# Start-up reordered around batch 0: casts shared with ScalarE, cross-attention preparation moved into the score loop, and TensorE kept busy while the stacks fill

A Trainium2 kernel in raw Bass, reviewed for correctness before it was run.

## The reference

~~~python
import numpy as np
import jax
import jax.numpy as jnp
def _softmax(x, axis=-1):
    return jax.nn.softmax(x, axis=axis)
def _gelu(x):
    return jax.nn.gelu(x, approximate=True)
def _silu(x):
    return jax.nn.silu(x)
def _sigmoid(x):
    return jax.nn.sigmoid(x)
def _layernorm(x, axis=-1, eps=1e-05):
    m = jnp.mean(x, axis=axis, keepdims=True)
    v = jnp.var(x, axis=axis, keepdims=True)
    return (x - m) / jnp.sqrt(v + eps)
def _scatter_add(tgt, idx, src, axis=0):
    return tgt.at[idx].add(src)
def _segment_sum(src, seg, n):
    return jax.ops.segment_sum(src, seg, n)
kernel_name = 'mk_decoder_preln_d1_seqx_r8_bef544'
def setup_inputs(seed: int=0):
    np.random.seed(seed)
    _w = jnp.asarray
    def _rec_inputs():
        import jax
        import jax.numpy as jnp
        _rk = jax.random.key(seed)
        x = -0.0005207 + 1.001 * jax.random.normal(jax.random.fold_in(_rk, 1), (4, 256, 128), jnp.float32)
        _lenS = 256 - jax.random.randint(jax.random.fold_in(_rk, 7), (4,), 0, max(1, 256 // 4) + 1, jnp.int32)
        _lenS2 = 256 - jax.random.randint(jax.random.fold_in(_rk, 8), (4,), 0, max(1, 256 // 4) + 1, jnp.int32)
        _ctx_1024P = jax.random.normal(jax.random.fold_in(_rk, 11), (4, 16, 128), jnp.float32)
        _ctx_1024c = jax.random.dirichlet(jax.random.fold_in(_rk, 511), 0.3 * jnp.ones((16,), jnp.float32), (4, 256))
        _ctx_1024t = jnp.einsum('bsk,bkd->bsd', _ctx_1024c, _ctx_1024P)
        _ctx_1024t = _ctx_1024t * jax.lax.rsqrt(jnp.mean(jnp.square(_ctx_1024t)) + 1e-12) * 0.953939
        ctx_1024 = -1.39393e-06 + 0.999914 * (_ctx_1024t + 0.3 * jax.random.normal(jax.random.fold_in(_rk, 611), (4, 256, 128), jnp.float32))
        return (x, ctx_1024)
    x, ctx_1024 = _rec_inputs()
    def _L0_attn_setup():
        import math
        import jax, jax.numpy as jnp
        import numpy as np
        B, S, H = (2, 256, 128)
        NH = 16
        HD = H // NH
        THETA = 10000.0
        def _rope_cache(seq_len, head_dim, theta):
            inv_freq = 1.0 / theta ** (jnp.arange(0, head_dim, 2, dtype=jnp.float32) / head_dim)
            pos = jnp.arange(seq_len, dtype=jnp.float32)
            freqs = jnp.outer(pos, inv_freq)
            emb = jnp.concatenate([freqs, freqs], -1)
            return (jnp.cos(emb), jnp.sin(emb))
        def _apply_rotary(x, cos, sin):
            d = x.shape[-1] // 2
            x1, x2 = (x[..., :d], x[..., d:])
            rotated = jnp.concatenate([-x2, x1], -1)
            return x * cos + rotated * sin
        key = jax.random.key(seed)
        ks = jax.random.split(key, 5)
        scale = 1.0 / math.sqrt(H)
        return {'x': jax.random.normal(ks[0], (B, S, H), jnp.float32), 'Wq': jax.random.normal(ks[1], (H, H), jnp.float32) * scale, 'Wk': jax.random.normal(ks[2], (H, H), jnp.float32) * scale, 'Wv': jax.random.normal(ks[3], (H, H), jnp.float32) * scale, 'Wo': jax.random.normal(ks[4], (H, H), jnp.float32) * scale}
    _L0_attn_all = _L0_attn_setup()
    _L0_attn_in = {k: v for k, v in _L0_attn_all.items() if k in ('Wq', 'Wk', 'Wv', 'Wo')}
    del _L0_attn_all
    def _L0_xattn_setup():
        import jax, jax.numpy as jnp
        import numpy as np
        DIM = 128
        HEADS = 16
        HEAD_DIM = DIM // HEADS
        SCALE = HEAD_DIM ** (-0.5)
        key = jax.random.key(seed)
        ks = jax.random.split(key, 6)
        B, Nq, Nkv = (2, 128, 256)
        s = DIM ** (-0.5)
        return {'x': jax.random.normal(ks[0], (B, Nq, DIM), jnp.float32), 'mem': jax.random.normal(ks[1], (B, Nkv, DIM), jnp.float32), 'W_kv': jax.random.normal(ks[2], (DIM, 2 * DIM), jnp.float32) * s, 'W_q': jax.random.normal(ks[3], (DIM, DIM), jnp.float32) * s, 'W_proj': jax.random.normal(ks[4], (DIM, DIM), jnp.float32) * s, 'b_proj': jax.random.normal(ks[5], (DIM,), jnp.float32) * 0.01}
    _L0_xattn_all = _L0_xattn_setup()
    _L0_xattn_in = {k: v for k, v in _L0_xattn_all.items() if k in ('W_kv', 'W_q', 'W_proj', 'b_proj')}
    del _L0_xattn_all
    def _L0_ffn_setup():
        import jax, jax.numpy as jnp
        import numpy as np
        B, T, H = (8, 256, 128)
        F = 512
        E = 8
        TOP_K = 2
        key = jax.random.key(seed)
        ks = jax.random.split(key, 6)
        s_h = 1.0 / np.sqrt(H)
        s_f = 1.0 / np.sqrt(F)
        return {'hidden_states': jax.random.normal(ks[0], (B, T, H), dtype=jnp.float32), 'gate_w': jax.random.uniform(ks[1], (H, E), minval=-s_h, maxval=s_h, dtype=jnp.float32), 'w1': jax.random.uniform(ks[2], (E, H, F), minval=-s_h, maxval=s_h, dtype=jnp.float32), 'b1': jax.random.uniform(ks[3], (E, F), minval=-s_h, maxval=s_h, dtype=jnp.float32), 'w2': jax.random.uniform(ks[4], (E, F, H), minval=-s_f, maxval=s_f, dtype=jnp.float32), 'b2': jax.random.uniform(ks[5], (E, H), minval=-s_f, maxval=s_f, dtype=jnp.float32)}
    _L0_ffn_all = _L0_ffn_setup()
    _L0_ffn_in = {k: v for k, v in _L0_ffn_all.items() if k in ('gate_w', 'w1', 'b1', 'w2', 'b2')}
    del _L0_ffn_all
    return {'x': x, 'ctx_1024': ctx_1024, 'L0_attn_Wq': _L0_attn_in['Wq'], 'L0_attn_Wk': _L0_attn_in['Wk'], 'L0_attn_Wv': _L0_attn_in['Wv'], 'L0_attn_Wo': _L0_attn_in['Wo'], 'L0_xattn_W_kv': _L0_xattn_in['W_kv'], 'L0_xattn_W_q': _L0_xattn_in['W_q'], 'L0_xattn_W_proj': _L0_xattn_in['W_proj'], 'L0_xattn_b_proj': _L0_xattn_in['b_proj'], 'L0_ffn_gate_w': _L0_ffn_in['gate_w'], 'L0_ffn_w1': _L0_ffn_in['w1'], 'L0_ffn_b1': _L0_ffn_in['b1'], 'L0_ffn_w2': _L0_ffn_in['w2'], 'L0_ffn_b2': _L0_ffn_in['b2']}
def reference(x, ctx_1024, L0_attn_Wq, L0_attn_Wk, L0_attn_Wv, L0_attn_Wo, L0_xattn_W_kv, L0_xattn_W_q, L0_xattn_W_proj, L0_xattn_b_proj, L0_ffn_gate_w, L0_ffn_w1, L0_ffn_b1, L0_ffn_w2, L0_ffn_b2):
    import jax
    import jax.numpy as jnp
    def _L0_attn_ref(x, Wq, Wk, Wv, Wo):
        import math
        import jax, jax.numpy as jnp
        import numpy as np
        B, S, H = (2, 256, 128)
        NH = 16
        HD = H // NH
        THETA = 10000.0
        def _rope_cache(seq_len, head_dim, theta):
            inv_freq = 1.0 / theta ** (jnp.arange(0, head_dim, 2, dtype=jnp.float32) / head_dim)
            pos = jnp.arange(seq_len, dtype=jnp.float32)
            freqs = jnp.outer(pos, inv_freq)
            emb = jnp.concatenate([freqs, freqs], -1)
            return (jnp.cos(emb), jnp.sin(emb))
        def _apply_rotary(x, cos, sin):
            d = x.shape[-1] // 2
            x1, x2 = (x[..., :d], x[..., d:])
            rotated = jnp.concatenate([-x2, x1], -1)
            return x * cos + rotated * sin
        b, s, h = x.shape
        q = (x @ Wq.T).reshape(b, s, NH, HD).transpose(0, 2, 1, 3)
        k = (x @ Wk.T).reshape(b, s, NH, HD).transpose(0, 2, 1, 3)
        v = (x @ Wv.T).reshape(b, s, NH, HD).transpose(0, 2, 1, 3)
        cos, sin = _rope_cache(s, HD, THETA)
        q = _apply_rotary(q, cos, sin)
        k = _apply_rotary(k, cos, sin)
        scale = 1.0 / math.sqrt(HD)
        attn = jnp.einsum('bhqd,bhkd->bhqk', q, k) * scale
        causal = jnp.triu(jnp.ones((s, s), dtype=bool), k=1)
        attn = jnp.where(causal, -jnp.inf, attn)
        attn = jax.nn.softmax(attn, axis=-1)
        out = jnp.einsum('bhqk,bhkd->bhqd', attn, v)
        out = out.transpose(0, 2, 1, 3).reshape(b, s, h)
        return out @ Wo.T
    def _L0_xattn_ref(x, mem, W_kv, W_q, W_proj, b_proj):
        import jax, jax.numpy as jnp
        import numpy as np
        DIM = 128
        HEADS = 16
        HEAD_DIM = DIM // HEADS
        SCALE = HEAD_DIM ** (-0.5)
        B, Nkv, C = mem.shape
        Nq = x.shape[1]
        kv = (mem @ W_kv).reshape(B, Nkv, 2, HEADS, HEAD_DIM)
        k = kv[:, :, 0].transpose(0, 2, 1, 3)
        v = kv[:, :, 1].transpose(0, 2, 1, 3)
        q = (x @ W_q).reshape(B, Nq, HEADS, HEAD_DIM).transpose(0, 2, 1, 3)
        attn = jnp.einsum('bhqd,bhkd->bhqk', q, k) * SCALE
        attn = jax.nn.softmax(attn, axis=-1)
        out = jnp.einsum('bhqk,bhkd->bhqd', attn, v)
        out = out.transpose(0, 2, 1, 3).reshape(B, Nq, C)
        return out @ W_proj + b_proj
    def _L0_ffn_ref(hidden_states, gate_w, w1, b1, w2, b2):
        import jax, jax.numpy as jnp
        import numpy as np
        B, T, H = (8, 256, 128)
        F = 512
        E = 8
        TOP_K = 2
        b, t, h = hidden_states.shape
        seq_rep = hidden_states.mean(axis=1)
        router_logits = seq_rep @ gate_w
        probs = jax.nn.softmax(router_logits.astype(jnp.float32), axis=-1)
        top_w, top_i = jax.lax.top_k(probs, TOP_K)
        top_w = top_w / top_w.sum(axis=-1, keepdims=True)
        top_w = top_w.astype(hidden_states.dtype)
        combine = jnp.zeros((b, E), dtype=hidden_states.dtype)
        combine = combine.at[jnp.arange(b)[:, None], top_i].set(top_w)
        out = jnp.zeros_like(hidden_states)
        for e in range(E):
            hmid = jax.nn.gelu(jnp.einsum('bth,hf->btf', hidden_states, w1[e]) + b1[e], approximate=False)
            y = jnp.einsum('btf,fh->bth', hmid, w2[e]) + b2[e]
            out = out + combine[:, e][:, None, None] * y
        return out
    x = x + _L0_attn_ref(_layernorm(x, axis=-1), L0_attn_Wq, L0_attn_Wk, L0_attn_Wv, L0_attn_Wo)
    x = x + _L0_xattn_ref(_layernorm(x, axis=-1), ctx_1024, L0_xattn_W_kv, L0_xattn_W_q, L0_xattn_W_proj, L0_xattn_b_proj)
    x = x + _L0_ffn_ref(_layernorm(x, axis=-1), L0_ffn_gate_w, L0_ffn_w1, L0_ffn_b1, L0_ffn_w2, L0_ffn_b2)
    return x
_drawn_inputs = setup_inputs
def setup_inputs(seed=0):
    import zlib
    import numpy as np
    out = dict(_drawn_inputs(seed))
    spreads = {}
    factors = {'L0_xattn_b_proj': 5.532, 'L0_ffn_b1': 4.914, 'L0_ffn_b2': 3.775}
    for name, (base, spread) in spreads.items():
        noise = np.random.default_rng([zlib.crc32(name.encode()), seed]).standard_normal(out[name].shape)
        drawn = base * np.exp(spread * noise) if base else spread * noise
        out[name] = jnp.asarray(drawn.astype(out[name].dtype))
    for name, factor in factors.items():
        out[name] = (out[name] * factor).astype(out[name].dtype)
    return out
~~~

## The kernel before

This version passed the check below.

Parts that the change does not touch are left out, as marked.

~~~python
from contextlib import ExitStack
import concourse.bass as bass
from concourse import mybir
ALU = mybir.AluOpType
ACT = mybir.ActivationFunctionType
AX_X = mybir.AxisListType.X
F32 = mybir.dt.float32
BF16 = mybir.dt.bfloat16
U32 = mybir.dt.uint32
NB, S, D = 4, 256, 128
P = 128
NT = S // P
NH, HD = 16, 8
NG, GH = 4, 4
NE, TOPK, FF = 8, 2, 512
NC = FF // P
NPART = 3
BLOCK = NPART * HD
ROWS = NPART * BLOCK
NFILL = NPART * NPART
MAXROW = ROWS
VW = 32
VC = HD + 1
SCALE = float(HD) ** -0.5
EPS = 1e-5
NHID = 4
UP_EARLY = 8
MASKED = -2.0 ** 100
FFN_STEPS = ((-11, "u0"), (-10, "u1"), (-9, "u2"), (-8, "u3"), (-4, "u4"), (-3, "u5"), (-2, "u6"), (-1, "u7"),
             (1, "g0 g1"), (2, "d0 g2 d1"), (3, "d2 g3"), (4, "g4 g5 d3 d4"), (5, "s0 g6 g7 d5"), (6, "u8 d6"),
             (8, "d7 u9 d8"), (9, "s1 u10 d9 u11 d10 d11 s2"),
             (10, "u12 u13 d12 u14 d13 u15 d14 d15 s3"))
LAG = 11
NJOB = 2 * NB
GRP_UNITS = (3, 4)
def plan():
    extra = {}
    def put(half, *step):
        extra.setdefault(half, []).append(step)
    start = [("ln_stats", 0, 0), ("ln_apply", 0, 0), ("ln_turn", 0, 0), ("ln_stats", 0, 1), ("ln_apply", 0, 1),
             ("qk_self", 0, 0), ("ln_turn", 0, 1), ("constants", 0, 0), ("ln_stats", 0, 2), ("ln_stats", 0, 3),
             ("qk_self", 0, 1), ("ctx_turn", 1, 0), ("ctx_turn", 1, 1), ("k_cross", 1, 0), ("ctx_turn", 1, 2),
             ("k_cross", 1, 1), ("ctx_turn", 1, 3), ("stack_fill", 0, 0), ("v_self", 0, 0),
             ("k_cross", 1, 2), ("v_cross", 1, 0), ("k_cross", 1, 3), ("v_cross", 1, 1), ("ln_apply", 0, 2),
             ("ln_apply", 0, 3), ("stack_fill", 0, 1), ("v_cross", 1, 2), ("v_cross", 1, 3),
             ("ln_turn", 0, 2), ("ln_turn", 0, 3), ("stack_write_k", 1, 0), ("stack_write_k", 1, 1),
             ("stack_write_k", 1, 2), ("stack_write_k", 1, 3)]
    for b in (2, 3):
        n = 8 * b - 16
        put(n + 1, "qk_self", 0, b)
        put(n + 9, "stack_write", 0, b)
        put(n + 10, "stack_read", 0, b)
    for b in range(1, NB):
        put(8 * b + 1, "v_self", 0, b)
    for j in range(NJOB):
        s, b = divmod(j, NB)
        n = 2 * NG * j
        put(n + 2 * NG, "max_rows", s, b)
        m = n + LAG + 10
        put(m, "o_turn", s, b)
        put(m + 1, "o_back", s, b)
        put(m + 2, "o_proj", s, b)
        put(m + 2, "ln_stats", s + 1, b)
        put(m + 3, "ln_apply", s + 1, b)
        put(m + 4, "ln_turn", s + 1, b)
        if s == 0:
            put(m, "stack_read_k", 1, b)
            put(m + 5, "q_cross", 1, b)
            put(m + 5, "stack_fill", 1, b)
        else:
            put(m + 5, "route_mean", 2, b)
            put(m + 6, "route", 2, b)
            put(m + 7, "route_pick", 2, b)
    last = 2 * NG * NJOB + LAG
    for half, names in FFN_STEPS:
        for name in names.split():
            q = int(name[1:])
            b, r = divmod(q, 2 * TOPK)
            if name[0] == "s":
                put(last + half, "moe_out", 0, q)
                continue
            kind = {"u": "moe_up", "g": "moe_gelu", "d": "moe_down"}[name[0]]
            put(last + half, kind, r // 2, b, r % 2)
    order = list(start)
    for half in range(last + 24):
        units = []
        for kind, m in (("scores_max", half), ("scores_exp", half - LAG)):
            n, h = divmod(m, 2)
            if 0 <= n < NJOB * NG:
                s, b = divmod(n // NG, NB)
                units += [(u - 2 * h, (kind, s, b, n % NG, u)) for u in range(2 * h, min(2 * h + 2, GRP_UNITS[s]))]
        order += [step for _, step in sorted(units, key=lambda unit: unit[0])]
        n, h = divmod(half - LAG - 2, 2)
        if 0 <= n < NJOB * NG:
# ... lines 95 to 124 left out
def build(nc, x, ctx_in, w_self, w_cross, b_proj, rope, gate_w, w1_biases, w2, out):
    steps, a_total, b_total = plan()
    use = {(st["kind"], st["s"], st["b"]): st["misc"] for st in steps if st["misc"]}
    scratch = nc.dram_tensor("scratch", [2, NB, 2, NPART, P, S], BF16).ap()
    with ExitStack() as ctx:
        def sb(name, shape, dt=F32):
            return ctx.enter_context(nc.sbuf_tensor(name, shape, dt))
        def sem(name):
            return ctx.enter_context(nc.semaphore(name))
# ... lines 134 to 159 left out
        parts = hid[:, 0:3].rearrange("p n c t -> p (n c t)").bitcast(BF16).rearrange(
            "p (b w i t) -> p b w i t", b=NB, w=2, i=NPART)
        parts_ctx = sb("parts_ctx", [P, NB, NPART, S], BF16)
        stackQ = sb("stackQ", [MAXROW + 2, NB, NH, S], BF16)
        stackK = sb("stackK", [MAXROW + 2, NB, NH, S], BF16)
        ones16 = sb("ones16", [P, S], BF16)
        V = sb("V", [P, 2, NB, NT, NH, VC])
        negmax = sb("negmax", [P, NB, NH, NT])
        maxT = sb("maxT", [NT * NH, NB, 2, P], BF16)
        E = sb("E", [P, 3, GH, NT, S])
# ... lines 170 to 177 left out
        NW = 6
        w1s = sb("w1s", [P, NW, FF + NC])
        w2s = sb("w2s", [P, NW, NC, D])
        psA = ctx.enter_context(nc.psum_tensor("psA", [P, 2, 512], F32))
        psB = ctx.enter_context(nc.psum_tensor("psB", [P, 2, 512], F32))
        psV = ctx.enter_context(nc.psum_tensor("psV", [P, 2, 512], F32))
        psM = ctx.enter_context(nc.psum_tensor("psM", [P, 2, 512], F32))
        def up_bank(q):
            if q < UP_EARLY:
                return psA[:, q % 2]
            return (psA[:, 0], psA[:, 1], psB[:, 0], psB[:, 1])[(q - UP_EARLY) % 4]
        def sum_bank(b):
            return psV[:, b % 2]
        x_in, ctx_loaded = sems("x_in"), sem("ctx_loaded")
        wQK_in, wVO_in, wC_in, rope_in = sem("wQK_in"), sem("wVO_in"), sem("wC_in"), sem("rope_in")
        gate_in, bproj_in = sem("gate_in"), sem("bproj_in")
        ident_set, consts, v_init, v_zeroed = sem("ident_set"), sem("consts"), sem("v_init"), sem("v_zeroed")
        ones16_set, ones_in = sem("ones16_set"), sem("ones_in")
        misc_full, misc_taken = sems("misc_full", 2), sems("misc_taken", 2)
        var_ready, rstd_ready, xn_ready = sem("var_ready"), sem("rstd_ready"), sem("xn_ready")
        parts_k_self, parts_q_self = sems("parts_k_self"), sems("parts_q_self")
        scr_k_self, scr_q_self = sems("scr_k_self"), sems("scr_q_self")
        parts_k, parts_q, scr_k = sems("parts_k"), sems("parts_q"), sems("scr_k")
        rope_first, qk_full = sem("rope_first"), sem("qk_full")
        q_in, k_in, maxrow_in = sems("q_in"), sems("k_in"), sems("maxrow_in")
        a_full, a_taken = sem("a_full"), sem("a_taken")
        b_full, b_taken = sem("b_full"), sem("b_taken")
        v_full, v_taken = sem("v_full"), sem("v_taken")
        probs_ready = sem("probs_ready")
        seqrep, bias_added = sem("seqrep"), sem("bias_added")
        chosen, weights_ready = sem("chosen"), sem("weights_ready")
        b2_in, bias2_added = sems("b2_in"), sem("bias2_added")
        w1_in, w2_in, w2_scaled = sems("w1_in", NW), sems("w2_in", NW), sem("w2_scaled")
        up_full, gelu_done, down_done = sem("up_full"), sem("gelu_done"), sem("down_done")
        up_taken, y_taken = sem("up_taken"), sem("y_taken")
        stored = sem("stored")
        dve_own, pool_own = sem("dve_own"), sem("pool_own")
        block = ctx.enter_context(nc.Block())
        @block.sync
        def _(sp):
            for b in range(NB):
                sp.dma_start(res[:, b], x[b].rearrange("(t p) d -> p t d", p=P)).then_inc(x_in[b], 16)
                if b == 0:
                    sp.dma_start(wQK[:, :, :], w_self[:, 0:2, :]).then_inc(wQK_in, 16)
                    sp.dma_start(rope_sb[:, :, :], rope).then_inc(rope_in, 16)
            sp.dma_start(ctx_tok[:, :, :, :],
# ... lines 224 to 227 left out
            sp.dma_start(bproj[:, :], b_proj.partition_broadcast(P)).then_inc(bproj_in, 16)
            def write_parts(s, b, which, src, done):
                sp.dma_start(scratch[s, b, which].rearrange("i p t -> p i t"), src).then_inc(done, 16)
            def read_q(s, b):
                src = scratch[s, b, 0]
                thrice = bass.AP(src.tensor, src.offset, [[NH * S, NPART * HD], [0, NPART], [1, NH * S]])
                sp.dma_start(stackQ[0:ROWS, b], thrice).then_inc(q_in[b], 16)
            def fill_k(b, i, r, ready):
                sp.wait_ge(ready, r + 1)
                sp.dma_start(stackK[i * BLOCK + r:(i + 1) * BLOCK:NPART, b], parts[:, b, 1, r]).then_inc(k_in[b], 16)
            def fill_q(b, i, r, ready):
                sp.wait_ge(ready, i + 1)
                sp.dma_start(stackQ[i * BLOCK + r:(i + 1) * BLOCK:NPART, b], parts[:, b, 0, i]).then_inc(q_in[b], 16)
            def read_k(s, b):
                src = scratch[s, b, 1]
                by_part = bass.AP(src.tensor, src.offset, [[NH * S, HD], [P * S, NPART], [1, NH * S]])
                for i in range(NPART):
                    r = i * NPART * HD
                    sp.dma_start(stackK[r:r + NPART * HD, b], by_part).then_inc(k_in[b], 16)
            sp.wait_ge(ones16_set, 1)
            for i in range(2):
                half = ones16[i * P // 2:(i + 1) * P // 2, :]
                sp.dma_start(stackK[MAXROW + i:MAXROW + i + 1].rearrange("o b h t -> o (b h) t"),
                             half).then_inc(ones_in, 16)
            for st in steps:
                kind, s, b = st["kind"], st["s"], st["b"]
# ... lines 254 to 261 left out
                if kind == "stack_write" and s == 0:
                    sp.wait_ge(parts_k_self[b], NPART)
                    write_parts(0, b, 1, parts[:, b, 1], scr_k_self[b])
                    sp.wait_ge(parts_q_self[b], NPART)
                    write_parts(0, b, 0, parts[:, b, 0], scr_q_self[b])
                if kind == "stack_read" and s == 0:
# ... lines 268 to 271 left out
                if kind == "stack_write_k":
                    sp.wait_ge(parts_k[b], NPART)
                    write_parts(s, b, 1, parts_ctx[:, b], scr_k[b])
                if kind == "stack_read_k":
# ... lines 276 to 278 left out
                if kind == "max_rows":
                    sp.wait_ge(misc_taken[st["misc"][0][0]], st["misc"][0][1])
                    for i in range(2):
                        sp.dma_start(stackQ[MAXROW + i:MAXROW + i + 1, b].rearrange("o h (t q) -> o (h t) q", t=NT),
# ... lines 283 to 306 left out
        def _(pool):
            own = [0]
            def then(ins):
                own[0] += 1
                ins.then_inc(pool_own, 1)
                pool.wait_ge(pool_own, own[0])
            def split(src, dst, ready):
                pool.tensor_copy(dst[:, 0], src).then_inc(ready, 1)
                pool.wait_ge(ready, 1)
                then(pool.tensor_tensor(src, src, dst[:, 0], ALU.subtract))
                pool.tensor_copy(dst[:, 1], src).then_inc(ready, 1)
                pool.wait_ge(ready, 2)
                pool.tensor_tensor(dst[:, 2], src, dst[:, 1], ALU.subtract).then_inc(ready, 1)
            def constants():
                pool.memset(euler[:, :], 2.718281828459045).then_inc(consts, 1)
                then(pool.memset(ident16[:, :], 0.0))
                pool.affine_select(out=ident16[:, :], in_=ident16[:, :], compare_op=ALU.not_equal, fill=1.0, base=0,
                                   pattern=[[-1, P]], channel_multiplier=1).then_inc(consts, 1)
                for m, sign in ((mask16, 1), (mask16T, -1)):
                    then(pool.memset(m[:, :, :], 0.0))
                    pool.affine_select(out=m[:, :, :], in_=m[:, :, :], compare_op=ALU.is_ge, fill=MASKED, base=0,
                                       pattern=[[0, GH], [-sign, P]], channel_multiplier=sign).then_inc(consts, 1)
            then(pool.memset(neg_half[:, :], -0.5))
            then(pool.memset(ident[:, :], 0.0))
# ... lines 331 to 333 left out
            pool.memset(V[:, :, :, :, :, HD:VC].rearrange("p w b t h o -> p (w b t) (h o)"), 1.0).then_inc(v_init, 1)
            pool.memset(ones[:, :], 1.0).then_inc(consts, 1)
            def rsqrt_var(n, b):
                pool.wait_ge(var_ready, n + 1)
                then(pool.tensor_scalar(rstd[:, b, :], mv[:, b, :, 1], EPS, None, ALU.add))
                pool.tensor_tensor(rstd[:, b, :], rstd[:, b, :], neg_half[:, :], ALU.pow).then_inc(rstd_ready, 1)
                pool.wait_ge(rstd_ready, n + 1)
            for st in steps:
                kind, s, b, g, misc = st["kind"], st["s"], st["b"], st["g"], st["misc"]
                if kind == "ln_stats":
                    rsqrt_var(st["norm"], b)
                if kind == "constants":
                    constants()
                if kind == "qk_self" and b >= 2:
                    for bank, k in misc:
                        pool.wait_ge(misc_taken[bank], k)
                    for w, ready in ((1, parts_k_self[b]), (0, parts_q_self[b])):
                        cs, sn = rot[:, b % 2, 0, w], rot[:, b % 2, 1, w]
                        then(pool.tensor_tensor(cs, cs, sn, ALU.add))
                        split(cs, parts[:, b, w], ready)
                if kind == "q_cross":
                    if b == 0:
                        pool.wait_ge(bproj_in, 16)
                    pool.wait_ge(xn_ready, NB + b + 1)
                    pool.tensor_tensor(res[:, b], res[:, b],
                                       bproj[:, :].rearrange("p (o d) -> p o d", o=1).to_broadcast([P, NT, D]),
                                       ALU.add).then_inc(bias_added, 1)
                if kind == "k_cross":
                    bank, k = misc[0]
                    pool.wait_ge(misc_taken[bank], k)
                    split(kc[:, b], parts_ctx[:, b], parts_k[b])
                if kind == "route":
                    bank, k = misc[0]
                    pool.wait_ge(misc_taken[bank], k)
                    pool.tensor_tensor(small[:, b, 1, 0:1], euler[:, 0:1], small[:, b, 0, 0:1],
                                       ALU.pow).then_inc(probs_ready, 1)
                if kind == "moe_up" and s == 0 and g == 0:
                    pool.wait_ge(weights_ready, b + 1)
                    pool.wait_ge(b2_in[b], 16 * TOPK)
                    for k in range(TOPK):
                        then(pool.tensor_scalar(b2all[:, k], b2all[:, k], small[:, b, 6, k:k + 1], None, ALU.mult))
                    then(pool.tensor_tensor(b2all[:, 0], b2all[:, 0], b2all[:, 1], ALU.add))
                    both = b2all[:, 0:1, :].to_broadcast([P, NT, D])
                    pool.tensor_tensor(res[:, b], res[:, b], both, ALU.add).then_inc(bias2_added, 1)
        @block.vector
        def _(dve):
            own = [0]
            def then(ins):
                own[0] += 1
                ins.then_inc(dve_own, 1)
                dve.wait_ge(dve_own, own[0])
            def split(src, dst, ready):
                dve.tensor_copy(dst[:, 0], src).then_inc(ready, 1)
                dve.wait_ge(ready, 1)
                then(dve.tensor_tensor(src, src, dst[:, 0], ALU.subtract))
                dve.tensor_copy(dst[:, 1], src).then_inc(ready, 1)
                dve.wait_ge(ready, 2)
                dve.tensor_tensor(dst[:, 2], src, dst[:, 1], ALU.subtract).then_inc(ready, 1)
            def rope_terms(bank, out, sem_done):
                h = P // 2
# ... lines 394 to 400 left out
            for st in steps:
                kind, s, b, g, misc, unit = st["kind"], st["s"], st["b"], st["g"], st["misc"], st["unit"]
                job = s * NB + b
                if kind == "ln_stats":
                    if s == 0:
                        dve.wait_ge(x_in[b], 16)
                    for t in range(NT):
                        last = dve.bn_stats(stats[:, b, t, :], res[:, b, t, :])
                        if t == NT - 1:
                            then(last)
                    for t in range(NT):
                        last = dve.bn_aggr(mv[:, b, t, :], stats[:, b, t, :])
                    last.then_inc(var_ready, 1)
                if kind == "ln_apply":
                    dve.wait_ge(rstd_ready, st["norm"] + 1)
                    for t in range(NT):
                        last = dve.tensor_scalar(xn[:, b, t, :], res[:, b, t, :], mv[:, b, t, 0:1], rstd[:, b, t:t + 1],
                                                 ALU.subtract, ALU.mult)
                    last.then_inc(xn_ready, 1)
                if kind == "qk_self":
                    if b < 2:
                        if b == 0:
                            dve.wait_ge(rope_in, 16)
                        dve.wait_ge(qk_full, b + 1)
                        rope_terms(psB[:, b], rot[:, b], rope_first)
                        dve.wait_ge(rope_first, b + 1)
                        for w, ready in ((1, parts_k_self[b]), (0, parts_q_self[b])):
                            cs = rot[:, b, 0, w]
                            then(dve.tensor_tensor(cs, cs, rot[:, b, 1, w], ALU.add))
                            split(cs, parts[:, b, w], ready)
                    else:
                        bank, k = misc[0]
                        dve.wait_ge(misc_full[bank], k)
                        dve.wait_ge(parts_q_self[b - 2], NPART)
                        rope_terms(psM[:, bank], rot[:, b % 2], misc_taken[bank])
                if kind == "q_cross":
                    bank, k = misc[0]
                    dve.wait_ge(misc_full[bank], k)
                    qq, dst = rot[:, b % 2, 0, 0], parts[:, b, 0]
                    dve.tensor_copy(dst[:, 0], psM[:, bank, 0:S]).then_inc(parts_q[b], 1)
                    dve.wait_ge(parts_q[b], 1)
                    dve.tensor_tensor(qq, psM[:, bank, 0:S], dst[:, 0], ALU.subtract).then_inc(misc_taken[bank], 1)
                    dve.wait_ge(misc_taken[bank], k)
                    dve.tensor_copy(dst[:, 1], qq).then_inc(parts_q[b], 1)
                    dve.wait_ge(parts_q[b], 2)
                    dve.tensor_tensor(dst[:, 2], qq, dst[:, 1], ALU.subtract).then_inc(parts_q[b], 1)
                if kind == "scores_max":
                    u, bank = st["u"], unit % 2
                    dve.wait_ge(a_full, unit + 1)
                    if s == 0 and u == 0:
                        h, nh, t = g * GH, GH, 0
                    elif s == 0:
                        h, nh, t = g * GH + 2 * (u - 1), 2, 1
                    else:
                        h, nh, t = g * GH + 2 * (u % 2), 2, u // 2
                    dve.tensor_reduce(negmax[:, b, h:h + nh, t], psA[:, bank].rearrange("p (h k) -> p h k", h=nh),
                                      AX_X, ALU.max, negate=True).then_inc(a_taken, 1)
                if kind == "max_rows":
                    bank, k = misc[0]
                    dve.wait_ge(misc_full[bank], k)
                    if s == 1:
                        dve.wait_ge(maxrow_in[b], 32)
                    m = psM[0:NT * NH, bank, 0:P]
                    then(dve.tensor_copy(maxT[:, b, 0, :], m))
                    dve.tensor_tensor(maxT[:, b, 1, :], m, maxT[:, b, 0, :], ALU.subtract).then_inc(misc_taken[bank], 1)
                if kind == "o_turn":
                    for t, (bank, k) in enumerate(misc):
# ... lines 468 to 471 left out
                        dve.tensor_tensor(oN[:, job % 2, t, :].rearrange("p (h c) -> p h c", c=HD), o[:, :, 0:HD], r,
                                          ALU.mult).then_inc(misc_taken[bank], 1)
                if kind == "o_proj":
                    bank, k = misc[0]
# ... lines 476 to 478 left out
                    y = psM[:, bank, 0:S].rearrange("p (t d) -> p t d", t=NT)
                    dve.tensor_tensor(res[:, b], res[:, b], y, ALU.add).then_inc(misc_taken[bank], 1)
                    dve.wait_ge(misc_taken[bank], k)
                if kind == "route_mean":
                    turned = use[("ln_turn", 2, b)][0]
                    dve.wait_ge(misc_taken[turned[0]], turned[1])
                    dve.tensor_scalar(xn[:, b, 0, :], ones[:, :], seqsum[:, b, 0:1], 1.0 / S, ALU.mult,
                                      ALU.mult).then_inc(seqrep, 1)
                if kind == "route":
# ... lines 488 to 491 left out
                    dve.max_index(top_i[:, b, :], v[:, 4], psM[:, bank, 0:NE]).then_inc(chosen, 1)
                    dve.tensor_tensor(v[:, 0, 0:1], v[:, 4, 1:2], v[:, 4, 0:1], ALU.subtract).then_inc(misc_taken[bank], 1)
                if kind == "route_pick":
                    v = small[:, b]
                    dve.wait_ge(probs_ready, b + 1)
                    then(dve.tensor_scalar(v[:, 5, 0:1], v[:, 1, 0:1], 1.0, None, ALU.add))
                    then(dve.reciprocal(v[:, 6, 0:1], v[:, 5, 0:1]))
                    dve.tensor_tensor(v[:, 6, 1:2], v[:, 6, 0:1], v[:, 1, 0:1], ALU.mult).then_inc(weights_ready, 1)
# ... lines 500 to 505 left out
                if kind == "moe_up" and 2 * (b * TOPK + s) + g < UP_EARLY:
                    n = b * TOPK + s
                    q = 2 * n + g
                    if q == 0:
                        for i in range(NB):
                            dve.wait_ge(q_in[i], (16 * NFILL if i < 2 else 16) + 16 * NFILL)
                    dve.wait_ge(up_full, q + 1)
                    dve.tensor_copy(hid[:, n % NHID, 2 * g:2 * g + 2, :],
                                    up_bank(q).rearrange("p (c t) -> p c t", c=2)).then_inc(up_taken, 1)
                if kind == "moe_out":
                    dve.wait_ge(down_done, 2 * TOPK * (b + 1))
                    dve.wait_ge(bias2_added, b + 1)
                    dve.tensor_tensor(res[:, b], res[:, b], sum_bank(b)[:, 0:S].rearrange("p (t d) -> p t d", t=NT),
                                      ALU.add).then_inc(y_taken, 1)
        @block.scalar
        def _(act):
            for st in steps:
                kind, s, b, g, misc, unit = st["kind"], st["s"], st["b"], st["g"], st["misc"], st["unit"]
                job = s * NB + b
                if kind == "ln_turn":
                    bank, k = misc[0]
                    act.wait_ge(misc_full[bank], k)
                    if s < 2:
                        act.activation(xnT[:, b, :], psM[:, bank, 0:S], ACT.Copy).then_inc(misc_taken[bank], 1)
                    else:
                        act.activation(xnT[:, b, :], psM[:, bank, 0:S], ACT.Copy,
                                       accum_out=seqsum[:, b, 0:1]).then_inc(misc_taken[bank], 1)
                if kind == "stack_fill" and s == 0 and b == 0:
                    for i in range(NPART):
                        for r in range(NPART):
                            act.wait_ge(parts_q_self[b], i + 1)
                            act.dma_start(stackQ[i * BLOCK + r:(i + 1) * BLOCK:NPART, b],
                                          parts[:, b, 0, i]).then_inc(q_in[b], 16)
                if kind == "ctx_turn":
                    bank, k = misc[0]
                    act.wait_ge(misc_full[bank], k)
                    act.activation(ctxT[:, b, :], psM[:, bank, 0:S], ACT.Copy).then_inc(misc_taken[bank], 1)
                if kind in ("v_self", "v_cross"):
                    bank, k = misc[0]
                    act.wait_ge(misc_full[bank], k)
                    act.activation(V[:, s, b, :, :, 0:HD],
                                   psM[:, bank, 0:S].rearrange("p (t h d) -> p t h d", t=NT, h=NH),
                                   ACT.Copy).then_inc(misc_taken[bank], 1)
                if kind == "k_cross":
                    bank, k = misc[0]
                    act.wait_ge(misc_full[bank], k)
                    act.activation(kc[:, b], psM[:, bank, 0:S], ACT.Copy).then_inc(misc_taken[bank], 1)
                if kind == "scores_exp":
                    grp = job * NG + g
                    u, bank = st["u"], unit % 2
                    if grp >= 3 and u == 0:
                        act.wait_ge(v_full, grp - 2)
                    act.wait_ge(b_full, unit + 1)
                    if s == 0 and u < 2:
                        dst = E[:, grp % 3, 2 * u:2 * u + 2, 0, :]
                    elif s == 0:
                        dst = E[:, grp % 3, :, 1, P:S]
                    else:
                        dst = E[:, grp % 3, 2 * (u % 2):2 * (u % 2) + 2, u // 2, :]
                    act.activation(dst, psB[:, bank].rearrange("p (h q) -> p h q", h=dst.shape[1]), ACT.Exp,
                                   scale=SCALE).then_inc(b_taken, 1)
                if kind == "values" and st["u"] == 1:
                    grp = job * NG + g
                    act.wait_ge(v_full, grp + 1)
                    if g == 0 and job >= 2:
                        for bank, k in use[("o_turn", *divmod(job - 2, NB))]:
                            act.wait_ge(misc_full[bank], k)
                    act.activation(oT[:, job % 2, g, :], psV[:, grp % 2, 0:S], ACT.Copy).then_inc(v_taken, 1)
                if kind == "o_back":
                    bank, k = misc[0]
                    act.wait_ge(misc_full[bank], k)
                    act.activation(oNT[:, job % 2, :], psM[:, bank, 0:S], ACT.Copy).then_inc(misc_taken[bank], 1)
                if kind in ("moe_up", "moe_gelu"):
                    n = b * TOPK + s
                    q = 2 * n + g
                    h = hid[:, n % NHID]
                    act.wait_ge(w1_in[n % NW], 16 * (n // NW + 1))
                    if kind == "moe_gelu":
                        act.wait_ge(up_taken, q + 1)
                    elif q >= UP_EARLY:
                        act.wait_ge(up_full, q + 1)
                        act.wait_ge(down_done, q - 2 * NHID + 1)
                    for c in range(2):
                        if kind == "moe_up" and q < UP_EARLY:
# ... lines 590 to 594 left out
        def _(pe):
            def misc_free(bank, k):
                if k > 1:
                    pe.wait_ge(misc_taken[bank], k - 1)
            def taken(kind, s, b):
                for bank, k in use[(kind, s, b)]:
                    pe.wait_ge(misc_taken[bank], k)
            def turn(src, bank):
                for t in range(NT):
                    last = pe.transpose(psM[:, bank, t * P:(t + 1) * P], src[:, t, :], ident[:, :])
                return last
            for st in steps:
# ... lines 607 to 610 left out
                bank, k = misc[0] if misc else (0, 0)
                if kind == "ln_turn":
                    if s == 0 and b == 0:
                        pe.wait_ge(ident_set, 1)
                    pe.wait_ge(xn_ready, st["norm"] + 1)
                    turn(xn[:, b], bank).then_inc(misc_full[bank], 1)
                if kind == "qk_self":
                    if b == 0:
                        pe.wait_ge(wQK_in, 16)
                    taken("ln_turn", 0, b)
                    dst, full = (psB[:, b], qk_full) if b < 2 else (psM[:, bank], misc_full[bank])
                    for w in range(2):
                        last = pe.matmul(dst[:, w * S:(w + 1) * S], wQK[:, w, :], xnT[:, b, :], start=True, stop=True)
                    last.then_inc(full, 1)
                if kind == "v_self":
                    if b == 0:
                        pe.wait_ge(wVO_in, 16)
                    for t in range(NT):
                        last = pe.matmul(psM[:, bank, t * P:(t + 1) * P], xnT[:, b, t * P:(t + 1) * P], wVO[:, 0, :],
                                         start=True, stop=True)
                    last.then_inc(misc_full[bank], 1)
                if kind == "ctx_turn":
                    if b == 0:
                        pe.wait_ge(ctx_loaded, 16)
                    turn(ctx_tok[:, b], bank).then_inc(misc_full[bank], 1)
                if kind == "k_cross":
                    if b == 0:
                        pe.wait_ge(wC_in, 16)
                    taken("ctx_turn", 1, b)
                    pe.matmul(psM[:, bank, 0:S], wC[:, 1, :], ctxT[:, b, :], start=True,
                              stop=True).then_inc(misc_full[bank], 1)
                if kind == "v_cross":
                    for t in range(NT):
                        last = pe.matmul(psM[:, bank, t * P:(t + 1) * P], ctxT[:, b, t * P:(t + 1) * P], wC[:, 2, :],
                                         start=True, stop=True)
                    last.then_inc(misc_full[bank], 1)
                if kind == "q_cross":
                    taken("ln_turn", 1, b)
                    pe.matmul(psM[:, bank, 0:S], wC[:, 0, :], xnT[:, b, :], start=True,
                              stop=True).then_inc(misc_full[bank], 1)
                if kind == "scores_max":
                    u, bank = st["u"], unit % 2
                    if unit == 0:
                        pe.wait_ge(consts, 5)
                    if g == 0 and u == 0:
                        own_fills = 16 * NFILL if b < 2 else 16
                        pe.wait_ge(q_in[b], own_fills + 16 * NFILL * s)
                        own_fills = 16 * NFILL if b < 2 else 16 * NPART
                        pe.wait_ge(k_in[b], own_fills + 16 * NPART * s)
                    if unit >= 2:
                        pe.wait_ge(a_taken, unit - 1)
                    if s == 0 and u == 0:
                        heads, t, keys = range(g * GH, (g + 1) * GH), 0, P
                    elif s == 0:
                        heads, t, keys = range(g * GH + 2 * (u - 1), g * GH + 2 * u), 1, S
                    else:
                        heads, t, keys = range(g * GH + 2 * (u % 2), g * GH + 2 * (u % 2) + 2), u // 2, S
                    for i, h in enumerate(heads):
                        last = pe.matmul(psA[:, bank, i * keys:(i + 1) * keys], stackQ[0:ROWS, b, h, t * P:(t + 1) * P],
                                         stackK[0:ROWS, b, h, 0:keys], start=(s == 1 or i == 0), stop=(s == 1),
                                         skip_group_check=True)
                    if s == 0:
                        blocks = psA[:, bank].rearrange("p (h k) -> p h k", h=len(heads))[:, :, keys - P:keys]
                        last = pe.matmul(blocks, ident16[:, :], mask16[:, 0:len(heads), :], start=False, stop=True,
                                         skip_group_check=True)
                    last.then_inc(a_full, 1)
                if kind == "max_rows":
                    pe.wait_ge(a_taken, a_units_until(job))
                    pe.transpose(psM[0:NT * NH, bank, 0:P], negmax[:, b], ident[:, :]).then_inc(misc_full[bank], 1)
                if kind == "scores_exp":
                    u, bank = st["u"], unit % 2
                    if g == 0 and u == 0:
                        pe.wait_ge(maxrow_in[b], 32 * (s + 1))
                    if unit >= 2:
                        pe.wait_ge(b_taken, unit - 1)
                    if s == 0 and u < 2:
                        heads, t, q0 = range(g * GH + 2 * u, g * GH + 2 * u + 2), 0, 0
# ... lines 688 to 691 left out
                    n = S - q0
                    if unit == 0:
                        pe.wait_ge(ones_in, 32)
                    for i, h in enumerate(heads):
# ... lines 696 to 739 left out
                if kind == "route":
# ... lines 741 to 743 left out
                    pe.matmul(psM[:, bank, 0:NE], xn[:, b, 0, :], gate_sb[:, :], start=True,
                              stop=True).then_inc(misc_full[bank], 1)
                if kind == "moe_up":
                    n = b * TOPK + s
# ... lines 748 to 782 left out
def kernel(x, ctx_1024, L0_attn_Wq, L0_attn_Wk, L0_attn_Wv, L0_attn_Wo, L0_xattn_W_kv, L0_xattn_W_q,
# ... lines 784 to 810 left out
    args = [nc.dram_tensor(k, v.shape, mybir.dt.from_np(v.dtype), kind="ExternalInput").ap() for k, v in arrays.items()]
    out = nc.dram_tensor("out_dram", (NB, S, D), F32, kind="ExternalOutput").ap()
# ... lines 813 to 816 left out
~~~

## The change

The change shortens the path to the first score matmul. For batch 0 the two bf16 casts of the rotated K and Q move to ScalarE (`qk_cast`), while VectorE does the sums and remainders, handing over through `first_sum` and `first_rest`. Context transposes and cross K/V projections move out of the start list into the halves of the score loop, with the cross K split now a separate `k_split` step on GpSimd. A `keep_warm` step runs throwaway matmuls into `psA[:, 0]` while the fill DMAs are in flight, so that TensorE's clock is up when the scores begin.

~~~diff
--- before.py
+++ after.py
@@ -24,8 +24,9 @@
 SCALE = float(HD) ** -0.5
 EPS = 1e-5
 NHID = 4
 UP_EARLY = 8
+WARM = 12
 MASKED = -2.0 ** 100
 FFN_STEPS = ((-11, "u0"), (-10, "u1"), (-9, "u2"), (-8, "u3"), (-4, "u4"), (-3, "u5"), (-2, "u6"), (-1, "u7"),
              (1, "g0 g1"), (2, "d0 g2 d1"), (3, "d2 g3"), (4, "g4 g5 d3 d4"), (5, "s0 g6 g7 d5"), (6, "u8 d6"),
              (8, "d7 u9 d8"), (9, "s1 u10 d9 u11 d10 d11 s2"),
@@ -37,20 +38,34 @@
     extra = {}
     def put(half, *step):
         extra.setdefault(half, []).append(step)
     start = [("ln_stats", 0, 0), ("ln_apply", 0, 0), ("ln_turn", 0, 0), ("ln_stats", 0, 1), ("ln_apply", 0, 1),
-             ("qk_self", 0, 0), ("ln_turn", 0, 1), ("constants", 0, 0), ("ln_stats", 0, 2), ("ln_stats", 0, 3),
-             ("qk_self", 0, 1), ("ctx_turn", 1, 0), ("ctx_turn", 1, 1), ("k_cross", 1, 0), ("ctx_turn", 1, 2),
-             ("k_cross", 1, 1), ("ctx_turn", 1, 3), ("stack_fill", 0, 0), ("v_self", 0, 0),
-             ("k_cross", 1, 2), ("v_cross", 1, 0), ("k_cross", 1, 3), ("v_cross", 1, 1), ("ln_apply", 0, 2),
-             ("ln_apply", 0, 3), ("stack_fill", 0, 1), ("v_cross", 1, 2), ("v_cross", 1, 3),
-             ("ln_turn", 0, 2), ("ln_turn", 0, 3), ("stack_write_k", 1, 0), ("stack_write_k", 1, 1),
-             ("stack_write_k", 1, 2), ("stack_write_k", 1, 3)]
-    for b in (2, 3):
-        n = 8 * b - 16
-        put(n + 1, "qk_self", 0, b)
-        put(n + 9, "stack_write", 0, b)
-        put(n + 10, "stack_read", 0, b)
+             ("ln_stats", 0, 2), ("ln_stats", 0, 3), ("constants", 0, 0), ("qk_self", 0, 0), ("ln_turn", 0, 1),
+             ("qk_cast", 0, 0), ("qk_self", 0, 1), ("ln_apply", 0, 2), ("ln_apply", 0, 3), ("stack_fill", 0, 0),
+             ("stack_fill", 0, 1), ("keep_warm", 0, 0)]
+    put(0, "ln_turn", 0, 2)
+    put(1, "ln_turn", 0, 3)
+    put(1, "qk_self", 0, 2)
+    put(2, "ctx_turn", 1, 0)
+    put(2, "v_self", 0, 0)
+    put(3, "k_cross", 1, 0)
+    put(3, "ctx_turn", 1, 1)
+    put(4, "k_cross", 1, 1)
+    put(4, "v_cross", 1, 0)
+    put(5, "qk_self", 0, 3)
+    put(5, "v_cross", 1, 1)
+    put(6, "ctx_turn", 1, 2)
+    put(7, "k_cross", 1, 2)
+    put(7, "ctx_turn", 1, 3)
+    put(8, "k_cross", 1, 3)
+    put(9, "v_cross", 1, 2)
+    put(10, "v_cross", 1, 3)
+    for b, half in ((2, 7), (3, 12)):
+        put(half, "stack_write", 0, b)
+        put(half + 1, "stack_read", 0, b)
+    for b in range(NB):
+        put(16 + 3 * b, "k_split", 1, b)
+        put(17 + 3 * b, "stack_write_k", 1, b)
     for b in range(1, NB):
         put(8 * b + 1, "v_self", 0, b)
     for j in range(NJOB):
         s, b = divmod(j, NB)
@@ -198,8 +213,9 @@
         parts_k_self, parts_q_self = sems("parts_k_self"), sems("parts_q_self")
         scr_k_self, scr_q_self = sems("scr_k_self"), sems("scr_q_self")
         parts_k, parts_q, scr_k = sems("parts_k"), sems("parts_q"), sems("scr_k")
         rope_first, qk_full = sem("rope_first"), sem("qk_full")
+        first_sum, first_rest = sem("first_sum"), sem("first_rest")
         q_in, k_in, maxrow_in = sems("q_in"), sems("k_in"), sems("maxrow_in")
         a_full, a_taken = sem("a_full"), sem("a_taken")
         b_full, b_taken = sem("b_full"), sem("b_taken")
         v_full, v_taken = sem("v_full"), sem("v_taken")
@@ -357,11 +373,11 @@
                     pool.wait_ge(xn_ready, NB + b + 1)
                     pool.tensor_tensor(res[:, b], res[:, b],
                                        bproj[:, :].rearrange("p (o d) -> p o d", o=1).to_broadcast([P, NT, D]),
                                        ALU.add).then_inc(bias_added, 1)
-                if kind == "k_cross":
-                    bank, k = misc[0]
-                    pool.wait_ge(misc_taken[bank], k)
+                if kind == "k_split":
+                    for bank, k in use[("k_cross", s, b)]:
+                        pool.wait_ge(misc_taken[bank], k)
                     split(kc[:, b], parts_ctx[:, b], parts_k[b])
                 if kind == "route":
                     bank, k = misc[0]
                     pool.wait_ge(misc_taken[bank], k)
@@ -423,8 +439,24 @@
                             dve.wait_ge(rope_in, 16)
                         dve.wait_ge(qk_full, b + 1)
                         rope_terms(psB[:, b], rot[:, b], rope_first)
                         dve.wait_ge(rope_first, b + 1)
+                        if b == 0:
+                            both = ((1, parts_k_self[b]), (0, parts_q_self[b]))
+                            for w, ready in both:
+                                dve.tensor_tensor(rot[:, b, 0, w], rot[:, b, 0, w], rot[:, b, 1, w],
+                                                  ALU.add).then_inc(first_sum, 1)
+                            for n, (w, ready) in enumerate(both):
+                                dve.wait_ge(first_sum, n + 1)
+                                dve.wait_ge(ready, 1)
+                                dve.tensor_tensor(rot[:, b, 0, w], rot[:, b, 0, w], parts[:, b, w, 0],
+                                                  ALU.subtract).then_inc(first_rest, 1)
+                            for n, (w, ready) in enumerate(both):
+                                dve.wait_ge(first_rest, n + 1)
+                                dve.wait_ge(ready, 2)
+                                dve.tensor_tensor(parts[:, b, w, 2], rot[:, b, 0, w], parts[:, b, w, 1],
+                                                  ALU.subtract).then_inc(ready, 1)
+                            continue
                         for w, ready in ((1, parts_k_self[b]), (0, parts_q_self[b])):
                             cs = rot[:, b, 0, w]
                             then(dve.tensor_tensor(cs, cs, rot[:, b, 1, w], ALU.add))
                             split(cs, parts[:, b, w], ready)
@@ -529,8 +561,13 @@
                         act.activation(xnT[:, b, :], psM[:, bank, 0:S], ACT.Copy).then_inc(misc_taken[bank], 1)
                     else:
                         act.activation(xnT[:, b, :], psM[:, bank, 0:S], ACT.Copy,
                                        accum_out=seqsum[:, b, 0:1]).then_inc(misc_taken[bank], 1)
+                if kind == "qk_cast":
+                    for n, done in enumerate((first_sum, first_rest)):
+                        for m, (w, ready) in enumerate(((1, parts_k_self[b]), (0, parts_q_self[b]))):
+                            act.wait_ge(done, m + 1)
+                            act.activation(parts[:, b, w, n], rot[:, b, 0, w], ACT.Copy).then_inc(ready, 1)
                 if kind == "stack_fill" and s == 0 and b == 0:
                     for i in range(NPART):
                         for r in range(NPART):
                             act.wait_ge(parts_q_self[b], i + 1)
@@ -647,12 +684,17 @@
                 if kind == "q_cross":
                     taken("ln_turn", 1, b)
                     pe.matmul(psM[:, bank, 0:S], wC[:, 0, :], xnT[:, b, :], start=True,
                               stop=True).then_inc(misc_full[bank], 1)
+                if kind == "keep_warm":
+                    pe.wait_ge(consts, 5)
+                    for gate, count, repeats in ((parts_q_self[0], NPART, WARM), (q_in[0], 16 * 5, WARM // 2)):
+                        pe.wait_ge(gate, count)
+                        for _ in range(repeats):
+                            pe.matmul(psA[:, 0], ident16[:, :], mask16[:, :, :].rearrange("p h k -> p (h k)"),
+                                      start=True, stop=True)
                 if kind == "scores_max":
                     u, bank = st["u"], unit % 2
-                    if unit == 0:
-                        pe.wait_ge(consts, 5)
                     if g == 0 and u == 0:
                         own_fills = 16 * NFILL if b < 2 else 16
                         pe.wait_ge(q_in[b], own_fills + 16 * NFILL * s)
                         own_fills = 16 * NFILL if b < 2 else 16 * NPART
~~~

## The check

The check is the build for the chip, then a run in the instruction-level simulator with its race detector on. The run must end, and the outputs must be finite and agree with the reference within bounds. The ways it can end:

A. it passes
B. a data race: two accesses to the same memory (SBUF, PSUM or DRAM) that nothing orders, a PSUM bank conflict among them
C. a semaphore race: a wait that different increments can meet, or an increment or clear that is not ordered with a wait and can change what the wait sees
D. deadlock or hang: instructions wait on each other for ever, whether the build finds the cycle, the simulator stops, or the run times out
E. NaN or inf turns up in an output or on the way
F. wrong values: finite, but they differ from the reference by more than the check allows
G. a read of memory that was never written or still holds another tile's data, or an access out of bounds
H. the build refuses the kernel: no space, an operand or instruction that the hardware rules do not allow, or a check of the builder such as low-precision accumulation
I. the chip stops the program with an error

## The review, before the run

**Batch 0 split, VectorE and ScalarE.** VectorE adds into `rot[:, 0, 0, w]` for w=1 and then w=0, raising `first_sum` to 1 and 2. ScalarE waits `m + 1`, casts into `parts[:, b, w, 0]` and raises `ready` to 1. VectorE overwrites `rot` only after `dve.wait_ge(ready, 1)`, so the write-after-read is closed. `first_rest` and `ready` 2 close the second round in the same way. The third increment of `ready` comes from VectorE after `dve.wait_ge(ready, 2)`. Each `parts_*_self[0]` therefore counts 1, 2, 3 in one fixed order, although two engines increment it. The fills that wait `r + 1` or `i + 1` read the right part.

**Reuse of `rot[:, 0]` by batch 2.** `dve.wait_ge(parts_q_self[b - 2], NPART)` still covers it. Q is the last one finished, and VectorE had already waited on K's ScalarE casts.

**Deadlock at `qk_cast`.** VectorE inside `qk_self` 0 waits for a later step. ScalarE has only `ln_turn` 0 1 in between, which needs `xn_ready` 2 from an earlier `ln_apply` and the other `psM` bank. There is no cycle. The `continue` skips nothing that matches `qk_self`.

**Moved cross work.** `v_cross` has no wait of its own for `ctxT` and relies on an earlier `k_cross` of the same batch. The halves for `k_cross`/`v_cross` are 3/4, 4/5, 7/9 and 8/10, so that order holds. `wC_in` is waited at `k_cross` 0 and `wVO_in` at `v_self` 0, both before other use. `qk_self` 2 and 3 come at halves 1 and 5, each after its `ln_turn`.

**`k_split`.** It takes bank and count from `use[("k_cross", s, b)]`, which exists with s=1. `kc[:, b]` is indexed per batch. Splits at halves 16, 19, 22, 25 precede the writes at 17, 20, 23, 26 and the reads at 21, 29, 37, 45. The declaration of `kc` is not shown, so an alias that only the old early split tolerated cannot be excluded.

**`psM` reuse.** Any order is safe while `misc_free` waits `k - 1` and every consumer follows the same step order. No new backward wait appears.

**`keep_warm` data.** `consts` reaches 5 (`ones`, `euler`, `ident16`, two masks). Removing the wait from `scores_max` is safe because TensorE passes `keep_warm` first. The output is 512 fp32 columns, one bank. Nobody reads it, and unit 0 begins with `start=True` on the same engine. `-2.0 ** 100` times 0 or 1 stays finite.

**`keep_warm` gates.** The first gate, `parts_q_self[0]` at 3, is that semaphore's final value. The second is `(q_in[0], 16 * 5, WARM // 2)`. Batch 0's Q fills are nine DMAs, each `.then_inc(q_in[b], 16)`, so the total is 144. ScalarE issues them in threes after parts 1, 2 and 3, and never waits for one to finish before issuing the next.

A wait for 80 can therefore be met by any five of the nine, or by portions of more. The Trainium skill's page "DMA: Bandwidth & Descriptors" says that completion is not FIFO per issuing engine, and that DMAs in flight on one semaphore make an intermediate count ambiguous. The other visible waits on DMA semaphores ask for everything then outstanding: 144 for these fills, 32 for `ones_in` and `maxrow_in`, `16 * TOPK` for `b2_in`. `x_in` is split per batch.

No data hangs on this wait, since the matmuls read only constants and the true consumer still waits 144. The values would be right. A detector that judges semaphores will still see a wait whose meeting increments are not determined. It passes only if same-queue DMA completions count as ordered. This line deserves the least trust.

**Numerics.** The casts and subtractions are the same operations on the same values as before.

Chances: A 0.26, B 0.05, C 0.60, D 0.03, E 0.01, F 0.02, G 0.01, H 0.02, I 0.00.

Forecast: C

## The result

The version failed with a semaphore race.

~~~text
SemaphoreRace: PE (I-1869) waits for semaphore $156 q_in0 >= 80, which can be met by Activation (I-1344) (incremented it to 16), Activation (I-1346) (incremented it to 32), Activation (I-1348) (incremented it to 48), Activation (I-1350) (incremented it to 64), Activation (I-1352) (incremented it to 80) and also by Activation (I-1348) (incremented it to 48), Activation (I-1350) (incremented it to 64), Activation (I-1352) (incremented it to 80), Activation (I-1354) (incremented it to 96), Activation (I-1356) (incremented it to 112): on hardware the wait may pass after either.
~~~

## The repair

A later version passed the same check. Against the failing version:

~~~diff
--- before.py
+++ after.py
@@ -19,19 +19,19 @@
 ROWS = NPART * BLOCK
 NFILL = NPART * NPART
 MAXROW = ROWS
 VW = 32
 VC = HD + 1
 SCALE = float(HD) ** -0.5
 EPS = 1e-5
 NHID = 4
 UP_EARLY = 8
-WARM = 12
+WARM = 16
 MASKED = -2.0 ** 100
 FFN_STEPS = ((-11, "u0"), (-10, "u1"), (-9, "u2"), (-8, "u3"), (-4, "u4"), (-3, "u5"), (-2, "u6"), (-1, "u7"),
              (1, "g0 g1"), (2, "d0 g2 d1"), (3, "d2 g3"), (4, "g4 g5 d3 d4"), (5, "s0 g6 g7 d5"), (6, "u8 d6"),
              (8, "d7 u9 d8"), (9, "s1 u10 d9 u11 d10 d11 s2"),
              (10, "u12 u13 d12 u14 d13 u15 d14 d15 s3"))
 LAG = 11
 NJOB = 2 * NB
 GRP_UNITS = (3, 4)
 def plan():
@@ -681,23 +681,22 @@
                         last = pe.matmul(psM[:, bank, t * P:(t + 1) * P], ctxT[:, b, t * P:(t + 1) * P], wC[:, 2, :],
                                          start=True, stop=True)
                     last.then_inc(misc_full[bank], 1)
                 if kind == "q_cross":
                     taken("ln_turn", 1, b)
                     pe.matmul(psM[:, bank, 0:S], wC[:, 0, :], xnT[:, b, :], start=True,
                               stop=True).then_inc(misc_full[bank], 1)
                 if kind == "keep_warm":
                     pe.wait_ge(consts, 5)
-                    for gate, count, repeats in ((parts_q_self[0], NPART, WARM), (q_in[0], 16 * 5, WARM // 2)):
-                        pe.wait_ge(gate, count)
-                        for _ in range(repeats):
-                            pe.matmul(psA[:, 0], ident16[:, :], mask16[:, :, :].rearrange("p h k -> p (h k)"),
-                                      start=True, stop=True)
+                    pe.wait_ge(parts_q_self[b], NPART)
+                    for _ in range(WARM):
+                        pe.matmul(psA[:, 0], ident16[:, :], mask16[:, :, :].rearrange("p h k -> p (h k)"), start=True,
+                                  stop=True)
                 if kind == "scores_max":
                     u, bank = st["u"], unit % 2
                     if g == 0 and u == 0:
                         own_fills = 16 * NFILL if b < 2 else 16
                         pe.wait_ge(q_in[b], own_fills + 16 * NFILL * s)
                         own_fills = 16 * NFILL if b < 2 else 16 * NPART
                         pe.wait_ge(k_in[b], own_fills + 16 * NPART * s)
                     if unit >= 2:
                         pe.wait_ge(a_taken, unit - 1)
~~~

## Which parts matter

Each of these was run through the same check:

- only the part of the repair at lines 28 to 28 (from `WARM = 12`) of the failing version: failed with a semaphore race, as before
- only the part of the repair at lines 690 to 694 (from `for gate, count, repeats in ((parts_q_self[0], NPART, WARM), (q_in[0],`) of the failing version: passed the check

## Why

The fault is the second gate of the new `keep_warm` step on TensorE:

`for gate, count, repeats in ((parts_q_self[0], NPART, WARM), (q_in[0], 16 * 5, WARM // 2)):`

It makes TensorE wait until `q_in[0]` reaches 80. The increments come from ScalarE's `stack_fill` branch for batch 0, whose loops over `i` and `r` issue NPART * NPART = 9 DMAs. Each ends in `.then_inc(q_in[b], 16)`, so the total is 144, and 80 is an intermediate value.

Nothing holds the DMAs back from each other. Before each one, ScalarE waits only on `act.wait_ge(parts_q_self[b], i + 1)`, which concerns the source data. It never waits for a fill to land before it issues the next. TensorE reaches the second gate only after `parts_q_self[0]` is 3, and by then none of ScalarE's nine waits can hold it any longer. All nine fills may be in flight together.

Which five complete first is therefore not determined. The tool shows two possible sets. One is the fills listed at 16, 32, 48, 64 and 80: the first five in issue order, three for `i` = 0 and two for `i` = 1. The other is those listed at 48, 64, 80, 96 and 112: the third to the seventh, which are the last for `i` = 0, all three for `i` = 1 and the first for `i` = 2. Either five adds up to 80, and the message says the wait "may pass after either".

The wait in `scores_max` on the same semaphore does not have this fault. It asks for `16 * NFILL` = 144 at s = 0, which only all nine fills can supply.

The repair deletes the entry `(q_in[0], 16 * 5, WARM // 2)` and keeps one gate, `pe.wait_ge(parts_q_self[b], NPART)`, before one burst of matmuls. With b = 0 that is the same first gate as before. The ambiguous wait no longer exists, so this is a cure and not a way around the check. No ordering is lost: the matmuls read only `ident16` and `mask16`, which `pe.wait_ge(consts, 5)` covers, and the true reader of the stack still waits for 144.

The runs of parts decide which lines matter. Changing only `WARM = 12` to 16 failed with a semaphore race as before. Changing only lines 690 to 694 passed, with `WARM` still 12. `WARM` sets the number of throwaway matmuls and has nothing to do with the fault.

That passing run also means that the rest of the reordering, including the ScalarE casts and the moved `k_split`, meets the check as it stands.

Another way to keep a second burst would be to gate it on 144 instead of 80 (not run). It would then start only when all of batch 0's Q fills had landed. The evidence does not show how either burst affects speed.

## On a chip

The code suggests no wrong results: the gated matmuls read only constants and write `psA[:, 0]`, which unit 0 restarts later on the same engine, so only the moment of the second burst would vary. The ambiguity itself is real on a chip, since the Trainium skill's page "DMA: Bandwidth & Descriptors" states that an intermediate count does not tell which bytes have landed and that completion is not in order of issue. No chip run is shown.

## The review in hindsight

The review forecast C and named the exact line. The deciding step was to count the increments behind `(q_in[0], 16 * 5, WARM // 2)`: nine fills of 16 make 144, ScalarE "never waits for one to finish before issuing the next", so 80 "can therefore be met by any five of the nine". The tool's two sets are two instances of that sentence.

It also separated the harmless data side from the semaphore side. It saw that no value depends on the wait and still did not conclude that the check would pass. The doubt it left open, whether completions on one queue count as ordered, is settled for this wait by the message: they do not.

One sentence goes further than its support. "The other visible waits on DMA semaphores ask for everything then outstanding" lists `ones_in`, `maxrow_in` and `b2_in`, but not `w1_in[n % NW]`, which is waited on at 16 * (n // NW + 1) and depends on slot reuse that is not worked out there. The passing run shows that this wait did not trip the check.

## What to carry to other kernels

When a wait is added on a semaphore that several DMAs increment, count every increment that can have been issued by that point, and which of them can still be in flight together. If the wait needs some of those in flight but not all of them, nothing determines which ones meet it; "five of nine" names no particular five, even when one engine issues all nine.

This holds for waits that guard no data too: a gate used only for timing is judged like any other. If an intermediate point is wanted, gate on a semaphore whose increments come in one fixed order, as `parts_q_self[0]` does here.
